# A change to a kernel

A Trainium2 kernel in Tile. Each change is traced through the code before it is run; then its result is given, and at the end why.

## The inputs

The reference program's inputs, by name, type and shape:

~~~text
x: float32 [6250, 256]
src: int32 [200000]
dst: int32 [200000]
edge_attr_128: float32 [200000, 128]
L0_gnn_W_edge: float32 [128, 256]
L0_gnn_b_edge: float32 [256]
L0_gnn_W1: float32 [256, 256]
L0_gnn_b1: float32 [256]
L0_gnn_W2: float32 [256, 256]
L0_gnn_b2: float32 [256]
L0_gnn_eps: float32 []
L0_gnn_gamma: float32 [256]
L0_gnn_beta: float32 [256]
L1_gnn_W: float32 [4, 256, 64]
L1_gnn_att: float32 [4, 128]
~~~

## The kernel

This version passes the check below. Parts that the changes do not touch are left out, as marked.

~~~python
from contextlib import ExitStack
import concourse.bass as bass
import concourse.tile as tile
from concourse import mybir
F32 = mybir.dt.float32
F32R = mybir.dt.float32r
BF16 = mybir.dt.bfloat16
I32 = mybir.dt.int32
AF = mybir.ActivationFunctionType
OP = mybir.AluOpType
AX = mybir.AxisListType
ET = mybir.EngineType
ds = bass.ds
PSUM = bass.MemoryType.PSUM
DRAM = bass.MemoryType.DRAM
P = 128
S = 14
D = 256
H = 4
F = 64
ZW = H * (F + 1)
ZR = ZW + H
WX = D + 2 * H + 1
EW = 3 * H // 2 + 1
# ... lines 25 to 44 left out
def gnn(ctx, tc, io, N, E):
# ... lines 46 to 48 left out
    G = len(gs) - 1
# ... lines 50 to 59 left out
    const = ctx.enter_context(tc.tile_pool(name="const", bufs=1))
    dram = ctx.enter_context(tc.tile_pool(name="dram", bufs=1, space=DRAM))
    z_tab = dram.tile([N, ZR], F32, name="z_tab")
    ed_tab = dram.tile([NW, EW], F32, name="ed_tab")
# ... lines 64 to 120 left out
    def order(r, pool):
        c0, c1, _ = parts[r]
# ... lines 123 to 149 left out
    whole0 = const.tile([P, G], F32, name="whole0")
# ... lines 151 to 163 left out
    def places_rest():
        nc.vector.tensor_scalar(ope, ope, 1.0, None, op0=OP.add)
        nc.vector.memset(eps_c, LN_EPS)
        nc.vector.tensor_scalar(fpart, first, iota_c, None, op0=OP.add)
# ... lines 168 to 171 left out
        nc.vector.scalar_tensor_tensor(ohlast, ohlast, 0.0, eqn, op0=OP.is_equal, op1=OP.mult)
        nc.vector.tensor_scalar(opem, ohlast, -1.0, 1.0, op0=OP.mult, op1=OP.add)
        nc.vector.tensor_scalar(opem, opem, ope, None, op0=OP.mult)
# ... lines 175 to 177 left out
        nc.vector.tensor_tensor(whole0, last, first, op=OP.is_equal)
        nc.vector.tensor_mul(whole0, whole0, keep0)
# ... lines 180 to 187 left out
    def tables(psum, wk):
# ... lines 189 to 192 left out
        dg = wk.tile([P, G], F32, tag="hw", name="dg")
# ... lines 194 to 204 left out
        nc.vector.tensor_reduce(vsum, vio, axis=AX.X, op=OP.add)
# ... lines 206 to 210 left out
        ws = wk.tile([P, D], F32, tag="ag", name="ws")
        for k in range(2):
            for a in range(2):
                nc.vector.tensor_mul(ws, wc[:, k, :D], att[:, a, :])
                nc.vector.tensor_reduce(wc[:, k, D + a * H:D + (a + 1) * H],
                                        ws.rearrange("p (h f) -> p h f", h=H), axis=AX.X, op=OP.add)
# ... lines 217 to 232 left out
    def break_columns():
        h = NSUB // 2
        for c0, c1 in ((1, h), (h, NSUB)):
            nc.vector.tensor_tensor(pen_f[:, c0:c1], dloc[:, c0:c1], dloc[:, c0 - 1:c1 - 1], op=OP.not_equal)
            nc.vector.tensor_scalar(pen_f[:, c0:c1], pen_f[:, c0:c1], -BIG, None, op0=OP.mult)
# ... lines 238 to 242 left out
    def break_rows(psum, wk):
# ... lines 244 to 273 left out
        nc.vector.tensor_scalar(pen[:G], pen[:G], -BIG, None, op0=OP.mult)
        nc.sync.dma_start(pen_tab, pen[:G].rearrange("g a p -> g (a p)"))
    def place_rows(t0, psum, wk):
# ... lines 277 to 282 left out
        nc.scalar.copy(pb[:w], pr[:w])
        nc.sync.dma_start(dl_tab[t0:t0 + w], pb[:w])
    def rsqrt_steps(out, var, tmp):
# ... lines 286 to 290 left out
        nc.vector.scalar_tensor_tensor(tmp, var, LN_EPS, tmp, op0=OP.add, op1=OP.mult)
        yield
        nc.vector.tensor_scalar(tmp, tmp, -0.5, 1.5, op0=OP.mult, op1=OP.add)
        yield
        nc.vector.tensor_mul(out, out, tmp)
    def weave(*steps):
        todo = list(steps)
        while todo:
            todo = [s_ for s_ in todo if next(s_, True) is None]
# ... lines 300 to 307 left out
    def rows_of(hw, psum, tag):
        p = psum.tile([P, D], F32, tag=tag, name="rows")
        for k in range(2):
            nc.tensor.transpose(p[:, k * P:(k + 1) * P], hw[:, k], ident)
        return p
    def finish(o, ag, h, rstd, pool):
        for _ in finish_steps(o, ag, h, rstd, pool):
            pass
    def finish_steps(o, ag, h, rstd, pool):
        den = ag[:, :, F]
        rd = pool.tile([P, H], F32, tag="rd", name="rd")
        nc.vector.tensor_copy(rd, den)
        nc.vector.scalar_tensor_tensor(rd, rd, 0.0, rd, op0=OP.is_le, op1=OP.add)
        nc.vector.reciprocal(rd, rd)
        t = pool.tile([P, D], F32, tag="fin", name="fin")
        nc.vector.tensor_tensor(t.rearrange("p (h f) -> p h f", f=F), ag[:, :, :F],
                                rd.unsqueeze(2).to_broadcast([P, H, F]), op=OP.mult)
        yield
        nc.vector.scalar_tensor_tensor(t, h, rstd, t, op0=OP.mult, op1=OP.add)
        s6 = pool.tile([P, 6], F32, tag="s6", name="s6")
        mv = pool.tile([P, 2], F32, tag="fmv", name="fmv")
        nc.vector.bn_stats(s6, t)
        nc.vector.bn_aggr(mv, s6)
        rs = pool.tile([P, 2], F32, tag="frs", name="frs")
        steps = rsqrt_steps(rs[:, :1], mv[:, 1:], rs[:, 1:])
        next(steps)
        yield
        weave(steps)
        nc.vector.scalar_tensor_tensor(rs[:, 1:], mv[:, :1], -1.0, rs[:, :1], op0=OP.mult, op1=OP.mult)
        nc.scalar.activation(o, t, AF.Identity, bias=rs[:, 1:], scale=rs[:, :1])
# ... lines 338 to 346 left out
    def mlp(hw, h2_dst, pool, pps, parts_=(None,)):
# ... lines 348 to 350 left out
        for m in range(2):
            for k in range(2):
                nc.tensor.matmul(p1[:, m, :], w1_sb[:, k, m * P:(m + 1) * P], hw[:, k, :w],
# ... lines 354 to 371 left out
    def part_stats(g, pool):
        def part(p2):
# ... lines 374 to 376 left out
            for m in range(2):
                nc.vector.scalar_tensor_tensor(pm[:, m], p2[:, m], 1.0, mk, op0=OP.mult, op1=OP.mult,
                                               accum_out=g_sum[:, m, g:g + 1])
            nc.vector.tensor_scalar(g_mean[:, :, g], g_sum[:, :, g], rnb[:, g:g + 1], None, op0=OP.mult)
            for m in range(2):
                nc.vector.scalar_tensor_tensor(pm[:, m], mk, g_mean[:, m, g:g + 1], pm[:, m],
                                               op0=OP.mult, op1=OP.subtract)
# ... lines 384 to 402 left out
    def merge(m, v, s_, m_, q_, n_, total, d):
        w = m_.shape[2]
        nc.vector.tensor_reduce(m, s_, axis=AX.X, op=OP.add)
        nc.vector.tensor_scalar(m, m, total, None, op0=OP.mult)
        nc.vector.tensor_tensor(d, m_, m.unsqueeze(2).to_broadcast([P, 2, w]), op=OP.subtract)
        nc.vector.tensor_mul(d, d, d)
        nc.vector.tensor_tensor(d, d, n_.unsqueeze(1).to_broadcast([P, 2, w]), op=OP.mult)
        nc.vector.tensor_add(d, d, q_)
        nc.vector.tensor_reduce(v, d, axis=AX.X, op=OP.add)
    def stats_early(pool, wk):
# ... lines 413 to 416 left out
        if SG > 0:
            rn = pool.tile([P, 1], F32, name="st_rn")
            nc.vector.tensor_reduce(en[:, :1], nbs[:, :SG], axis=AX.X, op=OP.add)
            nc.vector.tensor_scalar(rn, en[:, :1], 1.0, None, op0=OP.max)
            nc.vector.reciprocal(rn, rn)
            merge(ST["em"][:, :, 0], ST["eq"][:, :, 0], g_sum[:, :, :SG], g_mean[:, :, :SG], g_sq[:, :, :SG],
                  nbs[:, :SG], rn, wk.tile([P, D], F32, tag="ag", name="dif")[:, :2 * SG].rearrange("p (m g) -> p m g", m=2))
            nc.vector.tensor_scalar(ST["es"][:, :, 0], ST["em"][:, :, 0], en[:, :1], None, op0=OP.mult)
        nc.vector.tensor_copy(en[:, SE - G + SG:], nbs[:, SG:])
    def stats_of_groups(mv, mp):
# ... lines 427 to 430 left out
        nc.vector.tensor_scalar(var, var, 1.0 / N, 0.0, op0=OP.mult, op1=OP.max)
        nc.vector.tensor_add(mean, mean, b2_c)
    AHEAD = []
    with ExitStack() as st:
        gp = st.enter_context(tc.tile_pool(name="gp", bufs=11))
        ldp = st.enter_context(tc.tile_pool(name="ldp", bufs=1))
        wk = st.enter_context(tc.tile_pool(name="wk", bufs=2))
# ... lines 438 to 441 left out
        pps = st.enter_context(tc.tile_pool(name="pps", bufs=1, space=PSUM))
        carried = [None]
        wide = pen_f.shape[1] >= TB * D
        def totals(g, acc, xw, hw):
            ag = wk.tile([P, D], F32, tag="ag", name="ag")
            nc.vector.scalar_tensor_tensor(ag, xw, opem[:, g:g + 1], acc[:, 1], op0=OP.mult, op1=OP.add)
            nc.vector.tensor_add(ag, ag, acc[:, 0])
            pT = acc[:, 0].rearrange("p (k n) -> p k n", k=2)
            for k in range(2):
                nc.tensor.transpose(pT[:, k, :], ag[:, k * P:(k + 1) * P], ident)
            yield 3
            nc.scalar.copy(hw, pT)
            old = carried[0]
            if old is not None:
                nc.vector.tensor_add(hw[:, :, 0], hw[:, :, 0], old)
            if g + 1 < G:
                end = nc.values_load(span_i[:1, g:g + 1], engines=[ET.DVE], min_val=0, max_val=P - 1,
                                     skip_runtime_bounds_check_because="the value is clamped")
                new = wk.tile([P, 2], F32, tag="carry", name="carry")
                nc.vector.tensor_scalar(new, pT[:, :, ds(end, 1)].rearrange("p k o -> p (k o)"), keep0[:, g:g + 1],
                                        None, op0=OP.mult)
                if old is not None:
                    nc.vector.scalar_tensor_tensor(new, old, whole0[:, g:g + 1], new, op0=OP.mult, op1=OP.add)
                carried[0] = new
        HW = {}
        def flush(g, acc, xw):
            two = G - G % 2 - 2
            if g < two and g % 2 == 0:
                HW[g + 1] = wk.tile([P, 2, 2 * P], F32, tag="hw", name="hw")
                yield from totals(g, acc, xw, HW[g + 1][:, :, :P])
                return
            hw = HW.pop(g, None)
            if hw is None:
                hw = wk.tile([P, 2, P], F32, tag="hw", name="hw1")
                yield from totals(g, acc, xw, hw)
                both = [g]
            else:
                yield from totals(g, acc, xw, hw[:, :, P:])
# ... lines 480 to 483 left out
            yield from mlp(hw, lambda m, i: h2T[:, m, ds(bases[i], P)], wk, pps, [part_stats(q, wk) for q in both])
# ... lines 485 to 492 left out
        def first_table():
# ... lines 494 to 499 left out
            for i in range(len(todo) + LEAD):
# ... lines 501 to 509 left out
                if i >= LEAD:
                    a0, a1, n, b = todo[i - LEAD]
                    xr = loaded.pop(0)
                    nc.vector.tensor_tensor(xr, xr, b_bc[:n, :b], op=OP.add)
# ... lines 514 to 548 left out
        def zeros():
            for c0 in range(0, NW, 640):
                nc.scalar.copy(h2T[:, :, c0:min(c0 + 640, NW)], nil.to_broadcast([P, 2, min(640, NW - c0)]))
# ... lines 552 to 564 left out
        def features(k):
# ... lines 566 to 569 left out
            for i in range(w):
                nc.tensor.matmul(pt[:, i, :], EA.pop(gs[g] + j0 + i), we_sb, start=not g < GB, stop=(not g < GB or i == w - 1))
        def sums(k):
            g, j0, w = pairs_[k]
            nc.vector.tensor_add(PT[k][:, :w], PT[k][:, :w], XG.pop(k)[:, :w])
# ... lines 575 to 578 left out
        def lower(k):
            g, j0, w = pairs_[k]
            nc.vector.scalar_tensor_tensor(HL[k][:, :w, 1], PT.pop(k)[:, :w], 0.0, HL[k][:, :w, 0].bitcast(F32),
                                           op0=OP.max, op1=OP.subtract)
        def add_up(k):
            g, j0, w = pairs_[k]
            n = gs[g + 1] - gs[g]
            if j0 == 0:
                ACC[g] = pg.tile([P, 2, D], F32, tag="acc", name="acc")
            hl = HL.pop(k)
# ... lines 589 to 595 left out
        with tc.manual_schedule(engines={ET.DVE, ET.PE, ET.Activation, ET.SP}):
            def run(gen):
                for _ in gen:
                    pass
# ... lines 600 to 610 left out
            hots, active, extras, room = iter(()), [], [], [0]
# ... lines 612 to 615 left out
            def step(queue):
                while queue:
                    if next(queue[0], True) is None:
                        return True
                    queue.pop(0)
                return False
            def drive(k, hurry):
                for a in list(active):
                    if k >= a[0] and (a[2] > 0 or active[0] is a):
                        a[2] = next(a[1], 0)
# ... lines 626 to 631 left out
            for k in range(K + 2):
                g = pairs_[min(k, K - 1)][0]
                hurry = g >= G - 2
                if k < K and pairs_[k][1] == 0:
                    hots = hot(g + 1) if g + 1 < G else iter(())
# ... lines 637 to 642 left out
                    if g == GB - 1:
                        while step(rest):
                            pass
# ... lines 646 to 656 left out
                if k >= 2:
                    add_up(k - 2)
                    if k - 2 in lasts_:
                        gg = pairs_[k - 2][0]
                        active.append([k + (1 if hurry else 4), flush(gg, ACC.pop(gg), XW.pop(gg)), 1])
# ... lines 662 to 665 left out
                elif 2 <= k < 31 and k % 3:
                    next(fill, None)
                if j >= 1 and k >= 3:
                    next(hots, None)
                if k < K and pairs_[min(k + 1, K - 1)][0] != g:
                    run(hots)
                drive(k, hurry)
                if room[0]:
                    room[0] -= 1
                    if extras and next(extras[0], True) is not None:
                        extras.pop(0)
                        room[0] = 0
                if len(side) >= len(parts) - 1 or not rest:
                    step(side)
                if 2 <= k < K and k % 2 == 0:
                    step(rest)
                if g >= GB:
                    step(checks)
                if k < K and g == TG and pairs_[k][1] == 0:
                    while step(side):
                        pass
                    while step(checks):
                        pass
# ... lines 689 to 698 left out
            for q in (side, rest, checks, extras):
                while step(q):
                    pass
    if "h2T" in io:
        nc.sync.dma_start(io["h2T"].rearrange("(k p) n -> p k n", p=P), h2T)
    def middle(h2T, stats, ahead=()):
        with ExitStack() as st:
# ... lines 706 to 723 left out
            late = [ci for ci, (c0, c1) in enumerate(cs) if not any(a0 <= c0 and c1 <= a1 for a0, a1, _ in ahead)]
# ... lines 725 to 739 left out
            def add_x(ci):
                c0, c1 = cs[ci]
                hn = M["hn", ci][:, :, :c1 - c0]
                nc.vector.tensor_tensor(hn, hn, M.pop(("xt", ci)), op=OP.add)
# ... lines 744 to 757 left out
            def products(ci):
                c0, c1 = cs[ci]
                hn, sq = M.pop(("hn", ci)), M.pop(("sq", ci))
# ... lines 761 to 770 left out
            def tables_out(ci):
                c0, c1 = cs[ci]
                nb = (c1 - c0) // P
                qs = M.pop(("out", ci))
# ... lines 775 to 782 left out
                nc.vector.scalar_tensor_tensor(var[:, :nb], tm[:, :nb], -1.0, mm[:, :nb, 1], op0=OP.mult, op1=OP.add)
                nc.vector.tensor_scalar(var[:, :nb], var[:, :nb], 0.0, None, op0=OP.max)
                steps = rsqrt_steps(rr, var[:, :nb], tm[:, :nb])
                next(steps)
                yield
                weave(steps)
                zt = zts[ci % 3]
                for q, j, n in two:
                    rb = rr[:, j:j + n].unsqueeze(2).to_broadcast([P, n, H])
                    nc.vector.tensor_tensor(zt[:, j:j + n, ZW:], q[:, :n, D:D + H], rb, op=OP.mult)
                    nc.vector.tensor_tensor(e_all[:, c0 // P + j:c0 // P + j + n], q[:, :n, D + H:D + 2 * H], rb,
                                            op=OP.mult)
                    for b in range(n):
                        nc.scalar.activation(zt[:, j + b, :ZW].rearrange("p (h f) -> p h f", f=F + 1)[:, :, :F],
                                             q[:, b, :D].rearrange("p (h f) -> p h f", f=F), AF.Copy,
# ... lines 798 to 803 left out
            def dst_table(b0, b1):
                e7 = zp.tile([P, b1 - b0, EW], F32, name=f"e7_{b0}")
                nc.vector.tensor_copy(e7[:, :, EW - 1], r_all[:, b0:b1])
# ... lines 807 to 813 left out
            with tc.manual_schedule(engines={ET.DVE, ET.PE, ET.Activation, ET.SP}):
# ... lines 815 to 817 left out
                for zt in zts:
                    nc.vector.memset(zt[:, :, :ZW].rearrange("p b (h f) -> p b h f", f=F + 1)[:, :, :, F:], 1.0)
                nc.sync.dma_start(hT[:, :, NB * P:], zero)
                nc.sync.dma_start(ed_tab[NB * P:], zero[:, 0, :EW])
# ... lines 822 to 827 left out
                for i in range(nch + 3):
                    d = iter(tables_out(i - 3)) if 0 <= i - 3 < nch else iter(())
                    at(relus, i, 0)
                    next(d, None)
# ... lines 832 to 838 left out
                    next(d, None)
# ... lines 840 to 842 left out
                    if i in late and todo:
                        load(todo.pop(0))
# ... lines 845 to 849 left out
    with ExitStack() as st:
# ... lines 851 to 853 left out
        wk = st.enter_context(tc.tile_pool(name="wk2", bufs=3))
        yp = st.enter_context(tc.tile_pool(name="yp2", bufs=YB))
        ps = st.enter_context(tc.tile_pool(name="ps2", bufs=1, space=PSUM))
        pa = st.enter_context(tc.tile_pool(name="pa2", bufs=2, space=PSUM))
        exs = ps.tile([P, 2, S * H], F32, name="exs")
        pds = [ps.tile([P, S, H, 3], F32, name=f"pds{i}") for i in range(2)]
        trbk = ps.tile([P, 2 * P + 4 * H], F32, name="trbk")
        niota = one.tile([P, 1], F32, name="niota")
        nc.vector.tensor_scalar(niota, iota_c, -1.0, None, op0=OP.mult)
# ... lines 863 to 870 left out
        T = {"slot": 0}
# ... lines 872 to 877 left out
        def gather(g):
            n = size(g)
            slot = T["slot"] if T["slot"] + n <= RING * S else 0
            T["slot"] = slot + n
# ... lines 882 to 886 left out
            T["zg", g] = zg
        def loads(g):
# ... lines 889 to 893 left out
            edw = wk.tile([P, EW], F32, tag="edw", name="edw", bufs=9)
            nc.sync.dma_start(edw, ed_tab[ds(base, P)])
            T["dlb", g], T["edw", g] = dlb, edw
        def load_pen(g):
# ... lines 898 to 900 left out
            T["pen", g] = pen
        def load_h(g):
            base = nc.values_load(gf_i[:1, g:g + 1], engines=[ET.SP], min_val=0, max_val=N - 1,
                                  skip_runtime_bounds_check_because=IN_RANGE)
            hw = wk.tile([P, 2, P], F32, tag="hw", name="hw2")
            nc.sync.dma_start(hw, hT_tab.rearrange("(k p) n -> p k n", p=P)[:, :, ds(base, P)])
            T["hw", g] = hw
        def places(g):
            n = size(g)
            ohT = ohp.tile([P, SP_], BF16, tag="ohT", name="ohT", bufs=3)
            nc.scalar.activation(ohT[:, :n * P], T.pop(("dlb", g))[:, :n * P], AF.Square, bias=niota)
            T["ohT", g] = ohT
            yield
            nc.scalar.activation(ohT[:, :n * P], ohT[:, :n * P], AF.Relu, bias=1.0, scale=-2.0)
        def breaks(g):
            n = size(g)
            brk = wk.tile([P, S * H + 1], F32, tag="brk", name="brk", bufs=5)
            nc.scalar.copy(by_head(brk, g), pen_f[:, gs[g]:gs[g + 1]].unsqueeze(1).to_broadcast([P, H, n]))
            nc.scalar.copy(brk[:, H * n:H * n + 1], negs)
            T["brk", g] = brk
        def dst_parts(g):
            n = size(g)
            pd = T["pd", g] = pds[g % 2]
            ohT = T.pop(("ohT", g))
            for j in range(n):
                if j and j % 2 == 0:
                    yield
                nc.tensor.matmul(pd[:, j].rearrange("p h c -> p (h c)"), ohT[:, j * P:(j + 1) * P],
                                 T["edw", g].bitcast(BF16)[:, :3 * H], start=True, stop=True)
        def onehots(g):
            n = size(g)
            oh = T["oh", g] = ohp.tile([P, S, P], F32, tag="oh", name="oh", bufs=3)
            for i in range(n):
                nc.scalar.activation(oh[:, i], iota_r, AF.Square, bias=dloc[:, gs[g] + i:gs[g] + i + 1], scale=-1.0)
                if i % 4 == 3:
                    yield
            h = (n + 1) // 2
            for c0, c1 in ((0, h), (h, n)):
                if c1 > c0:
                    nc.scalar.activation(oh[:, c0:c1], oh[:, c0:c1], AF.Relu, bias=1.0, scale=-2.0)
                yield
        def scan_on(out, v, g):
            n = H * size(g)
            nc.vector.tensor_tensor_scan(out[:, :n], T["brk", g][:, :n], v[:, :n], -BIG, op0=OP.add, op1=OP.max)
        def scan_back(out, v, g):
            n = H * size(g)
            nc.vector.tensor_tensor_scan(out[:, :n][:, ::-1], T["brk", g][:, 1:n + 1][:, ::-1], v[:, :n][:, ::-1],
                                         -BIG, op0=OP.add, op1=OP.max)
        def logits(g):
            n = H * size(g)
            e = wk.tile([P, S * H], F32, tag="e", name="e")
            v = wk.tile([P, S * H], F32, tag="v", name="v")
            nc.vector.tensor_reduce(by_edge(e, g), T.pop(("pd", g))[:, :size(g)], axis=AX.X, op=OP.add)
            nc.vector.tensor_add(by_edge(e, g), by_edge(e, g), T["zg", g][:, :, ZW:])
            nc.vector.scalar_tensor_tensor(e[:, :n], e[:, :n], SLOPE, e[:, :n], op0=OP.mult, op1=OP.max)
            nc.vector.tensor_scalar(v[:, :n], e[:, :n], 0.0, NEG, op0=OP.is_equal, op1=OP.mult)
            nc.vector.tensor_add(v[:, :n], v[:, :n], e[:, :n])
            run = wk.tile([P, S * H], F32, tag="run", name="run")
            scan_on(run, v, g)
            top = wk.tile([P, S * H], F32, tag="top", name="top")
            scan_back(top, run, g)
            tr = trbk[:H, :2 * P].rearrange("h (c p) -> h c p", c=2)
            nc.tensor.transpose(tr[:, 0], by_head(top, g)[:, :, size(g) - 1], ident)
            nc.tensor.transpose(tr[:, 1], by_head(top, g)[:, :, 0], ident)
            T["v", g], T["top", g], T["tr", g] = v, top, tr
        def rows_between(g):
            pen, tr = T.pop(("pen", g)), T.pop(("tr", g))
            down, up = downs[g % 3], ups[g % 3]
            nc.vector.tensor_tensor_scan(down[:, 1:], pen[:, 1, :P], tr[:, 0], down[:, :1], op0=OP.add, op1=OP.max)
            nc.vector.tensor_tensor_scan(up[:, :P][:, ::-1], pen[:, 2, :P][:, ::-1], tr[:, 1][:, ::-1], -BIG,
                                         op0=OP.add, op1=OP.max)
            both = wk.tile([H, 2, P], F32, tag="both", name="both")
            nc.vector.tensor_add(both[:, 0], down[:, :P], pen[:, 0, :P])
            nc.vector.tensor_add(both[:, 1], up[:, 1:], pen[:, 0, 1:])
            if g + 1 < G:
                nc.scalar.copy(downs[(g + 1) % 3][:, :1], down[:, P:])
            b0 = 2 * P + g % 2 * 2 * H
            bk = trbk[:, b0:b0 + 2 * H].rearrange("p (c h) -> p c h", c=2)
            for c in range(2):
                nc.tensor.transpose(bk[:, c], both[:, c], ident[:H, :H])
            T["bk", g] = bk
        def maxima(g):
            n, w = H * size(g), size(g)
            top, bk, v = T.pop(("top", g)), T.pop(("bk", g)), T.pop(("v", g))
            ends = by_head(top, g)[:, :, 0:w:w - 1]
            nc.vector.tensor_tensor(ends, ends, bk.rearrange("p c h -> p h c"), op=OP.max)
            run = wk.tile([P, S * H], F32, tag="run2", name="run2")
            scan_on(run, top, g)
            m = wk.tile([P, S * H], F32, tag="m", name="m")
            scan_back(m, run, g)
            nc.vector.tensor_sub(v[:, :n], v[:, :n], m[:, :n])
            ex = exs[:, g % 2]
            nc.scalar.activation(ex[:, :n], v[:, :n], AF.Exp)
            T["ex", g] = ex
            if g > 0:
                dm = wk.tile([1, H], F32, tag="dm", name="dm")
                nc.vector.tensor_tensor(dm, bk[:1, 0], by_head(m, g)[:1, :, 0], op=OP.subtract)
                nc.scalar.activation(dm, dm, AF.Exp)
                T["dm", g] = dm
            T.pop(("brk", g))
        def weigh(g, j0, w):
            n = size(g)
            if j0 == 0:
                T["acc", g] = pa.tile([P, H, F + 1], F32, tag="acc", name="acc2")
            y = yp.tile([P, 2, H, F + 1], F32, tag="y", name="y")
            nc.vector.tensor_tensor(
                y[:, :w], T["zg", g][:, j0:j0 + w, :ZW].rearrange("p s (h f) -> p s h f", f=F + 1),
                by_edge(T["ex", g], g)[:, j0:j0 + w].unsqueeze(3).to_broadcast([P, w, H, F + 1]), op=OP.mult)
# ... lines 1009 to 1034 stand in the diff
                nc.sync.dma_start(io["out"][ds(obase, P)], o)
            else:
                nc.gpsimd.indirect_dma_start(
                    out=io["out"], out_offset=bass.IndirectOffsetOnAxis(ap=oidx[:, g - G + KT:g - G + KT + 1], axis=0), in_=o, in_offset=None,
                    bounds_check=N - 1, oob_is_err=False)
        def pairs(g):
            n = size(g)
            return [(j, min(2, n - j)) for j in range(0, n, 2)]
        turn = max(0, G - SHORT)
        def among(gg):
            return [g for g in gg if 0 <= g < G]
        def summed(i):
            return among([i - 2] if i <= turn else [i - 2, i - 1] if i == turn + 1 else [i - 1])
        def run(gen):
            for _ in gen:
                pass
        def step(queue):
            while queue:
                if next(queue[0], True) is None:
                    return
                queue.pop(0)
        with tc.manual_schedule(engines={ET.DVE, ET.PE, ET.Activation, ET.SP}):
            gather(0)
            for g in among(range(3)):
                loads(g)
            for g in among(range(2)):
                run(places(g))
                run(dst_parts(g))
            for g in among([2]):
                run(places(g))
            breaks(0)
            out = []
            for i in range(G + 2):
                work = summed(i)
                units = [(g, *u) for g in work for u in pairs(g)]
                hots = [onehots(g) for g in summed(i + 1)]
                outs = [leave(g) for g in summed(i - 1) if ("acc", g) in T]
                parts_, spots = iter(()), []
                if i + 1 < G:
                    gather(i + 1)
                if i + 3 < G:
                    loads(i + 3)
                    spots = [places(i + 3)]
                if i < G:
                    load_pen(i)
                for g in work:
                    load_h(g)
# ... lines 1082 to 1089 stand in the diff
                        if parts:
                            next(parts_, None)
                if i == G - 1 and i > turn + 1:
                    for j in range(len(units)):
                        some(1)
                        if j % 2:
                            step(outs)
                        else:
                            step(hots)
                    while outs or hots:
                        step(outs)
# ... lines 1101 to 1140 stand in the diff
        with ExitStack() as st:
            one = st.enter_context(tc.tile_pool(name="slow", bufs=1))
            lo_f = one.tile([P, 1], F32, name="lo_f")
            lo_i = one.tile([P, 1], I32, name="lo_i")
            b_f = one.tile([P, 1], F32, name="b_f")
            nc.vector.memset(b_f, 0.0)
            with tc.For_i(0, NB, 1):
                nc.vector.tensor_scalar(lo_f, b_f, float(N - P), None, op0=OP.min)
                nc.vector.tensor_copy(lo_i, lo_f)
                nc.vector.tensor_scalar(b_f, b_f, float(P), None, op0=OP.add)
                base = nc.values_load(lo_i[:1], engines=[ET.SP, ET.Activation], min_val=0, max_val=N - P,
                                      skip_runtime_bounds_check_because="the value is a minimum with the bound")
                body(lo_f, base)
    def edge_columns(t, lo_f, pool):
        sc_ = pool.tile([P, 1], I32, tag="s_src", name="s_src")
        dc_ = pool.tile([P, 1], I32, tag="s_dst", name="s_dst")
        nc.sync.dma_start(sc_, io["src_p"][:, ds(t, 1)])
        nc.sync.dma_start(dc_, io["dst_p"][:, ds(t, 1)])
        dl = pool.tile([P, 1], F32, tag="s_dl", name="s_dl")
        nc.vector.tensor_copy(dl, dc_)
        nc.vector.tensor_sub(dl, dl, lo_f)
        oh = pool.tile([P, P], F32, tag="s_oh", name="s_oh")
        nc.vector.tensor_scalar(oh, iota_r, dl, None, op0=OP.is_equal)
        return sc_, oh
    def slow_first(h2T, lo_f, base):
        with ExitStack() as st:
            pool = st.enter_context(tc.tile_pool(name="sl0", bufs=1))
            pps = st.enter_context(tc.tile_pool(name="sl0p", bufs=1, space=PSUM))
            tot = pool.tile([P, D], F32, name="tot")
            nc.vector.memset(tot, 0.0)
            with tc.For_i(0, NSUB, 1) as t:
                sc_, oh = edge_columns(t, lo_f, pool)
                ea1 = pool.tile([P, P], F32, name="ea1")
                nc.sync.dma_start(ea1, io["eaT"][:, ds(t * P, P)])
                tt = edge_messages(False, 1, lambda i: sc_, lambda i: ea1, pool, pool, pps)
                nc.vector.tensor_scalar(tt[:, 0], tt[:, 0], 0.0, None, op0=OP.max)
                acc = pps.tile([P, D], F32, name="s_acc")
                nc.tensor.matmul(acc, oh, tt[:, 0], start=True, stop=True)
                nc.vector.tensor_add(tot, tot, acc)
            xw = pool.tile([P, 2, P], F32, name="xw")
            nc.sync.dma_start(xw, io["xT"].rearrange("(k p) n -> p k n", p=P)[:, :, ds(base, P)])
            pT = pps.tile([P, 2, P], F32, tag="pt", name="s_pT")
            for k in range(2):
                nc.tensor.transpose(pT[:, k, :], tot[:, k * P:(k + 1) * P], ident)
            hw = pool.tile([P, 2, P], F32, name="s_hw")
            nc.vector.scalar_tensor_tensor(hw, xw, ope, pT, op0=OP.mult, op1=OP.add)
            for _ in mlp(hw, lambda m, i: h2T[:, m, ds(base, P)], pool, pps):
                pass
    def slow_second(lo_f, base):
        with ExitStack() as st:
            pool = st.enter_context(tc.tile_pool(name="sl1", bufs=1))
            pps = st.enter_context(tc.tile_pool(name="sl1p", bufs=1, space=PSUM))
            fp = pool.tile([P, 1], F32, name="s_fp")
            nc.vector.tensor_add(fp, iota_c, lo_f)
            e7w = pool.tile([P, EW], F32, name="s_edw")
            nc.sync.dma_start(e7w, ed_tab[ds(base, P)])
            edw = e7w.bitcast(BF16)[:, :3 * H]
            hw = pool.tile([P, 2, P], F32, name="s_hw2")
            nc.sync.dma_start(hw, hT_tab.rearrange("(k p) n -> p k n", p=P)[:, :, ds(base, P)])
            sel = pool.tile([H, H, P], F32, name="s_sel")
            nc.vector.tensor_copy(sel, ident[:H, :H].unsqueeze(2).to_broadcast([H, H, P]))
            mw = pool.tile([P, H], F32, name="s_mw")
            nc.vector.memset(mw, -BIG)
            tot = pool.tile([P, H, F + 1], F32, name="s_tot")
            nc.vector.memset(tot, 0.0)
            m3 = pool.tile([P, H, 3], BF16, name="s_m3")
            def logits(t):
                sc_, oh = edge_columns(t, lo_f, pool)
                zg = pool.tile([P, ZR], F32, tag="s_zg", name="s_zg")
                nc.gpsimd.indirect_dma_start(out=zg, out_offset=None, in_=z_tab,
                                             in_offset=bass.IndirectOffsetOnAxis(ap=sc_, axis=0))
                dbc = pool.tile([P, P], I32, tag="s_dbc", name="s_dbc")
                nc.sync.dma_start(dbc, io["dst_row"][ds(t * P, P)].partition_broadcast(P))
                ohT = pool.tile([P, P], BF16, tag="s_ohT", name="s_ohT")
                nc.vector.tensor_scalar(ohT, dbc, fp, None, op0=OP.is_equal)
                pd = pps.tile([P, H, 3], F32, tag="s_pd", name="s_pd")
                nc.tensor.matmul(pd.rearrange("p h c -> p (h c)"), ohT, edw, start=True, stop=True)
                e = pool.tile([P, H], F32, tag="s_e", name="s_e")
                v = pool.tile([P, H], F32, tag="s_v", name="s_v")
                nc.vector.tensor_reduce(e, pd, axis=AX.X, op=OP.add)
                nc.vector.tensor_add(e, e, zg[:, ZW:])
                nc.vector.scalar_tensor_tensor(e, e, SLOPE, e, op0=OP.mult, op1=OP.max)
                nc.vector.tensor_scalar(v, e, 0.0, NEG, op0=OP.is_equal, op1=OP.mult)
                nc.vector.tensor_add(v, v, e)
                return zg, oh, ohT, v
            with tc.For_i(0, NSUB, 1) as t:
# ... lines 1227 to 1230 left out
                nc.scalar.copy(vT, pv)
                pen = pool.tile([P, P], F32, name="s_pen")
                nc.vector.tensor_scalar(pen, ohT, -1.0, BIG, op0=OP.add, op1=OP.mult)
# ... lines 1234 to 1237 left out
                nc.vector.tensor_tensor(u, pb, pen.unsqueeze(1).to_broadcast([P, H, P]), op=OP.add)
# ... lines 1239 to 1242 left out
            with tc.For_i(0, NSUB, 1) as t:
# ... lines 1244 to 1248 left out
                nc.vector.tensor_reduce(md, pd, axis=AX.X, op=OP.add)
# ... lines 1250 to 1252 left out
                y = pool.tile([P, H, F + 1], F32, name="s_y")
                nc.vector.tensor_tensor(y, zg[:, :ZW].rearrange("p (h f) -> p h f", f=F + 1),
                                        v.unsqueeze(2).to_broadcast([P, H, F + 1]), op=OP.mult)
                acc = pps.tile([P, ZW], F32, name="s_acc1")
                nc.tensor.matmul(acc, oh, y.rearrange("p h f -> p (h f)"), start=True, stop=True)
                nc.vector.tensor_add(tot, tot, acc.rearrange("p (h f) -> p h f", f=F + 1))
            o = pool.tile([P, D], F32, name="s_o")
            finish(o, tot, rows_of(hw, pps, "s_px"), e7w[:, EW - 1:], pool)
# ... lines 1261 to 1271 left out
    with tc.For_i(0, redo, 1):
        with tc.tile_pool(name="tab_s", bufs=1) as ts_:
# ... lines 1274 to 1280 left out
def kernel(**inputs):
# ... lines 1282 to 1295 left out
    def columns(v):
        return v.reshape(2, P).T
    xT = np.zeros((D, NW), x.dtype)
    xT[:, :N] = x.T
# ... lines 1300 to 1311 left out
    arrays = {
# ... lines 1313 to 1316 left out
        "dst_row": by_part(padded(dst, EP, -1)).T.reshape(-1),
# ... lines 1318 to 1323 left out
        "W_h": a["L1_gnn_W"].transpose(1, 0, 2).reshape(D, H * F),
        "att": a["L1_gnn_att"].reshape(H, 2, F).transpose(1, 0, 2).reshape(2 * H * F),
# ... lines 1326 to 1337 left out
kernel.debug = {}
~~~

## The check

Each version is built for the chip and then run in the instruction-level simulator with its race detector on. The run must end, and the outputs must be finite and agree with the reference within bounds. A version can fail by a data race, a semaphore race, a deadlock, NaN or inf, wrong values, a read of memory that it has not written, or a refusal by the build. The simulator fills memory that was never written with NaN and refuses most reads of bytes that still belong to an earlier tile. Tile gives a tile its slot at its first write; tiles of one tag take their slots in the order in which the code first writes them, while other ready work may be reordered; a deadlock over slots is found when the kernel is built.

## Change 1, to the kernel above

~~~diff
--- before.py
+++ after.py
@@ -1009,26 +1009,37 @@
             for i in range(w):
                 nc.tensor.matmul(T["acc", g].rearrange("p h f -> p (h f)"), T["oh", g][:, j0 + i, :],
                                  y[:, i].rearrange("p h f -> p (h f)"), start=(j0 + i == 0), stop=(j0 + i == n - 1))
-        def carry(g):
+        def leave(g):
             acc = T["acc", g]
+            px = rows_of(T.pop(("hw", g)), ps, "px")
             if g > 0:
                 pcs = wk.tile([1, ZW], F32, tag="pcs", name="pcs")
                 nc.scalar.copy(pcs, T.pop(("pc", g - 1)))
+            yield
+            if g + 1 < G:
+                ag = wk.tile([P, H, F + 1], F32, tag="ag2", name="ag2", bufs=2)
+                nc.scalar.copy(ag, acc)
+            yield
+            if g > 0:
                 cr = wk.tile([1, H, F + 1], F32, tag="cr", name="cr")
+                if g > 1:
+                    nc.vector.scalar_tensor_tensor(pcs, T.pop(("cr", g - 1)).rearrange("p h f -> p (h f)"),
+                                                   whole0[:1, g - 1:g], pcs, op0=OP.mult, op1=OP.add)
                 nc.vector.tensor_tensor(cr, pcs.rearrange("p (h f) -> p h f", f=F + 1),
                                         T.pop(("dm", g)).unsqueeze(2).to_broadcast([1, H, F + 1]), op=OP.mult)
                 nc.vector.tensor_add(acc[:1], acc[:1], cr)
+                T["cr", g] = cr
+            o = wk.tile([P, D], F32, tag="o", name="o")
+            steps = finish_steps(o, T.pop(("acc", g)), px, T.pop(("edw", g))[:, EW - 1:], wk)
+            next(steps)
+            yield
             if g + 1 < G:
-                ag = wk.tile([P, H, F + 1], F32, tag="ag2", name="ag2", bufs=2)
-                nc.scalar.copy(ag, acc)
                 pc = T["pc", g] = ps.tile([1, ZW], F32, tag="pc", name="pc")
                 nc.tensor.matmul(pc, ohlast[:, g:g + 1], ag.rearrange("p h f -> p (h f)"), start=True, stop=True)
-        def leave(g):
-            px = rows_of(T.pop(("hw", g)), ps, "px")
+            next(steps)
             yield
-            carry(g)
-            o = wk.tile([P, D], F32, tag="o", name="o")
-            yield from finish_steps(o, T.pop(("acc", g)), px, T.pop(("edw", g))[:, EW - 1:], wk)
+            for _ in steps:
+                pass
             if g + KT < G:
                 obase = nc.values_load(gout[:1, g:g + 1], engines=[ET.SP], min_val=0, max_val=N - P,
                                        skip_runtime_bounds_check_because="the value is a minimum with the bound")
@@ -1082,8 +1093,6 @@
                     maxima(g)
                 if i + 2 < G:
                     parts_ = dst_parts(i + 2)
-                if i + 1 < G:
-                    breaks(i + 1)
                 def some(k, parts=True):
                     for _ in range(min(k, len(units))):
                         weigh(*units.pop(0))
@@ -1101,40 +1110,47 @@
                         step(hots)
                     logits(i)
                     out = [leave(g) for g in work]
-                    step(out)
-                    step(out)
+                    for _ in range(3):
+                        step(out)
                     rows_between(i)
                     step(out)
                     continue
                 while out:
                     step(out)
+                if i + 1 < G:
+                    breaks(i + 1)
                 step(outs)
-                some(1, False)
-                step(spots)
-                step(spots)
                 for g in among([i - 1] if i <= turn else []):
                     rows_between(g)
+                step(spots)
+                some(1, False)
                 if i < G:
                     logits(i)
-                some(1)
-                step(hots)
+                step(spots)
                 some(1)
                 step(hots)
                 some(1)
                 step(outs)
                 step(hots)
+                some(1)
+                step(hots)
                 for g in among([i] if i >= turn else []):
                     rows_between(g)
+                step(outs)
                 some(1)
                 step(hots)
                 step(outs)
                 some(1)
                 step(hots)
+                some(1)
                 while outs:
                     step(outs)
                 while units or hots:
                     some(1)
                     step(hots)
+                    if len(work) > 1 and not out and len(units) < 4:
+                        out = [leave(work[0])]
+                    step(out)
                 for _ in parts_:
                     pass
     def blocks(body):
~~~

### Trace

1. The diff in order.
   - `carry` is folded into `leave`. The first stage has `px` and `pcs`, the second copies `acc` to `ag`, and the third makes `cr`, with a new term from `T["cr", g-1]` and `whole0`. The fourth runs the `pc` matmul, and the fifth finishes. Tags: px, pcs, ag2, cr, o, pc.
   - `breaks(i + 1)` moves after `while out` (tag brk).
   - The G-1 branch steps `out` three times before `rows_between`, once after.
   - `rows_between(i-1)` moves ahead of the steps of `spots` (trbk, downs, ups).
   - The order of `some`, `spots`, `hots` and `outs` changes; the new body is counted in step 5.
   - The last loop may create `out = [leave(work[0])]` and steps it.

2. Is the carry algebra the same? The old code added `cr` to `acc[:1]`, then copied `ag`, so `pc` held the carry whenever `ohlast` picked row 0. Now `nc.scalar.copy(ag, acc)` comes before `nc.vector.tensor_add(acc[:1], acc[:1], cr)`, so `pc` lacks it. The missing amount is cr(g-1) when group g-1's last row is row 0 and the next group continues it. The printed definition is `whole0 = (last == first) * keep0`, and `totals` uses the same form: `old * whole0[g] + new`. For g=0 there is no cr. For g=1 `pcs` alone is pc(0), and cr(1)=pc(0)*dm(1). For g=2, pcs = cr(1)*whole0[1] + pc(1), then times dm(2). cr(1) is already on group 1's maximum, as the old `acc` was. The lines building `keep0` and `eqn` are left out. Their printed uses agree with one meaning.

3. Are the new operands legal and written? `T.pop(("cr", g - 1))` is [1,4,65], flattened to [1,260]. `pcs` is [1,260] and `whole0[:1, g-1:g]` is [1,1]. All are SBUF, start at partition 0 and are fp32. Two SBUF inputs in one quadrant meet the Trainium skill's rule for the Vector engine. `whole0` lives in `const` and is written by `places_rest` during the first layer. `cr` has 3 buffers in `wk2`: cr(g-1) and cr(g) are two live tiles. The pop at g>1 finds cr(g-1), since g-1 is at least 1 and its third stage ran earlier.

4. Does anything leave the PSUM accesses of `acc` unordered? ScalarE reads acc into `ag`, VectorE adds into acc[:1], and VectorE reads it again in `finish_steps`. The Trainium skill (PSUM) says that two engines on one bank and quadrant collide. All accesses go through one tile handle, so the framework records read-after-write and write-after-read, and serializes the bank. `pc` (1040 bytes) keeps one bank. pc(g-1) is read in stage 1 of leave(g), and pc(g) is written in stage 4. px(g) is last read in stage 4, and px(g+1) is written only by the next leave's stage 1.

5. Middle trip, work=[i-2], size 14, 7 units. The body gives `some(1, False)` and six `some(1)`: all 7 units. `outs` is stepped four times before its drain; stage 3 pops acc(i-3). `hots` gets five steps, for a generator with five yields at n=14. At n=14, unit 8 comes only in the last loop, after `while outs`. For shorter groups a unit of the next acc can come at the seventh `some`, still after stage 3. With `pa` at 2 buffers no slot wait points forward.

6. Does `dst_parts(i+2)` overwrite `pds[i%2]` before `logits(i)` reads it? The only `some` before `logits(i)` has parts=False. Closed by that argument. `places(i+3)` writes a third ohT, after ohT(i+1) was drained in the preceding trip by `for _ in parts_`. The Relu after `logits(i)` still precedes its reader in the next trip.

7. `rows_between(i-1)` must precede `logits(i)`, which overwrites the single `tr` region. It does. Its `bk` half is (i-1)%2, whose old user i-3 was read by `maxima(i-3)` one trip before. `breaks(i+1)` runs in trip i, and brk(i+1) is first read by logits(i+1). Under 5 buffers, the live set is about i-1 to i+1, hence no shortage.

8. G-1 branch: `out=[leave(G-2)]` gets stages 1, 2, 3, then 4. At i=G, `outs` is built with `if ("acc", g) in T`. Three steps popped acc in stage 3, so no second `leave(G-2)` is made. `while out` then finishes it. Two steps before `rows_between` plus one after would also have reached stage 3.

9. The new early leave, at i=turn+1 with work=[turn-1, turn]. For 14 tiles each there are 14 units. Seven go before the last loop. In it the counts after `some(1)` are 6, 5, 4, then 3: leave(turn-1) starts, stage 1. At 2 comes stage 2, at 1 stage 3, at 0 stage 4. `hots` ended in the first of these trips, so the loop exits with `out` at stage 4. acc(turn-1) is popped, so the next `outs` holds only leave(turn). The test `not out` does not fire twice, because stage 5 has not run. Loads of `hw` reach hw(turn-2), hw(turn-1), hw(turn): 3 tiles in 3 buffers.

10. Who runs stage 5? On an ordinary next trip `while out` does, before `step(outs)`. If the next trip is the G-1 branch, that is turn+2 = G-1 or SHORT=3, `out = [leave(g) for g in work]` would drop it and one block would stay unwritten. SHORT is defined in left-out lines. Likewise much shorter groups at turn could exit before stage 3 and give a duplicate leave. The group sizes are also left out. Neither is shown to occur.

11. Does leave(turn) find pc(turn-1)? It is written in stage 4, reached above, and popped in stage 1 of leave(turn). `edw` has 9 buffers; from i-3 to i+3 only 7 are live.

12. Weighing: no certain fault appears. The riskiest new access is the split carry, closed by the `whole0` term that `totals` mirrors. The early `leave` is closed by `while out`, unless the unseen SHORT is 3. The forecast is a pass, with some room for wrong or unwritten output from that dropped generator.

Verdict before the run: it passes the check (chance of passing: 77 in 100).

### Result

The version passed the check.

## Why change 1 passed

A near version deadlocked:

~~~text
DeadlockException: Deadlock detected!
Tile acc2_41032 (needed by I-41035, InstMatmult from kernel.py::1010) is waiting for a slot of tag 'acc' of pool 'pa2' (bufs=2); all of that tag's slots are held by acc2_40812, acc2_40925.
If the tiles on a line above must be live at the same time, raise bufs= for their tag or give some of them another tag.
  line 1347, in kernel: with tile.TileContext(nc) as tc, ExitStack() as ctx:
~~~

From that version to this one:

~~~diff
--- before.py
+++ after.py
@@ -1149,4 +1149,7 @@
                     some(1)
                     step(hots)
+                    if len(work) > 1 and not out and len(units) < 4:
+                        out = [leave(work[0])]
+                    step(out)
                 for _ in parts_:
                     pass
~~~

The riskiest place is the trip after `i == turn + 1`. Two groups, turn-1 and turn, are summed in that one trip, so both slots of tag `acc` in `pa` are held at its end. The next trip opens with `step(outs)`, one stage of leave(turn-1), and then `some(1, False)`, whose `weigh` opens a third acc. The last accesses of acc(turn-1) are in stage 3, in `finish_steps` before its first yield, which that order would place later.

The near version's message says this: a matmul of `weigh` waits for tag `acc` with both slots held. That the holders are turn-1 and turn is likely, as the message gives only tile names. The differing lines `out = [leave(work[0])]` and `step(out)` start leave(turn-1) with under four units left. With full groups it passes stage 3 in that loop, and `while out` finishes it before the next trip's first unit. The rule comes from the message and from Tile's slot allocation.

The split carry holds too: `ag` is copied before `cr` is added, and `whole0[:1, g - 1:g]` puts the missing term back.

On a chip. No chip run of this version is shown, and a pass in the simulator leaves that open.

The trace in hindsight. Step 9 came nearest: it ran the early leave through stage 4, but used it only to exclude a duplicate leave. The slot need in the following trip, which is the reason for those lines, was not worked out; step 5 closed the slots on one ordinary trip. Step 5 is right that "unit 8 comes only in the last loop", though an eighth unit exists only where two groups are summed; its "no slot wait points forward" was not shown for the trip after that one. Step 10 rested on the left-out SHORT and group sizes; the pass indicates that neither a dropped nor a duplicate leave spoiled this run. Step 2 rested partly on the left-out lines of `keep0` and `eqn`; the correct outputs support it for the tested input.

To carry over. When one trip of a software-pipelined loop handles two groups, count the PSUM slots held at the start of the following trip, and check that the oldest tile's last reader is written before the first write that needs a third slot.
